# A change to a kernel

A Trainium2 kernel in raw Bass. Each change is traced through the code before it is run; then its result is given, and at the end why.

## The inputs

The reference program's inputs, by name, type and shape:

~~~text
x: float32 [128, 128, 2048]
itok_B_0_15: int32 [128]
itok_B_8_3872: int32 [128]
L0_cond_weights: float32 [16, 128, 128]
L1_cond_log_dt: float32 [128]
L1_cond_C: float32 [128, 64, 2]
L1_cond_log_A_real: float32 [128, 64]
L1_cond_A_imag: float32 [128, 64]
L1_cond_D: float32 [128]
~~~

## The kernel

This version passes the check below. Parts that the changes do not touch are left out, as marked.

~~~python
import concourse.bass as bass
from concourse import mybir
from contextlib import ExitStack
B, H, T = 128, 128, 2048
P = 128
N = 64
NCOND = 16
CHUNK = 256
NSEG = 2
SEG = T // NSEG
NCH = SEG // CHUNK
NBLK = SEG // P
BANK = 512
NQ = SEG // BANK
SLOTS = 4
GROUPS = H // SLOTS
AHEAD = 4
ROWS_FIRST = B + AHEAD
SETUP = 2, 4, 19, 20, 28, 29
ROW_GROUPS = (B - AHEAD) // SLOTS
PAD = 1024
PIECE = 256
COPIES = 16
KROW = P + CHUNK
ROUND = 12582912.0
LOG2E = 1.4426950408889634
LN2 = (0.693359375, -2.12194440e-4)
TWO_PI = (6.28125, 1.9350051879882812e-3, 3.019915981956752e-7)
INV_2PI = 0.15915494309189535
SIN_SCALE = 6.283185
EXP_POLY = [1 / 5040, 1 / 720, 1 / 120, 1 / 24, 1 / 6, 0.5, 1.0, 1.0]
HIGH, LOW = 17, 16
NEXP = HIGH + LOW
NTRIG = 2 * NEXP
COL_P1, COL_P2, COL_Q1, COL_Q2 = 0, HIGH, 2 * HIGH, 2 * HIGH + LOW
COL_M, COL_R, COL_DP = NTRIG, NTRIG + 2, NTRIG + 4
NCOL = NTRIG + 5
HS = 16
C_EYE, C_SWAP, C_ONES, C_TAU, C_OFF, C_EXP, C_DELTA = 0, 128, 256, 384, 384 + NTRIG, 384 + 2 * NTRIG, 384 + 2 * NTRIG + NEXP
NCONST = C_DELTA + CHUNK
def s4d_program(nc, x, cond, length, weights, log_dt, c_in, log_a_real, a_imag, d_in, const_in, out):
    fp32, fp32r, int32, uint8 = mybir.dt.float32, mybir.dt.float32r, mybir.dt.int32, mybir.dt.uint8
    ALU = mybir.AluOpType
    ACT = mybir.ActivationFunctionType
    x1_dram = [nc.dram_tensor(f"x1_scratch{i}", (B, H * SEG + PAD), fp32, kind="Internal").ap() for i in range(NSEG)]
    k_dram = nc.dram_tensor("k_scratch", (H, COPIES, 3 * KROW), fp32, kind="Internal").ap()
    b_dram = nc.dram_tensor("b_scratch", (H, P, 4 * P), fp32, kind="Internal").ap()
    edge_dram = nc.dram_tensor("edge_scratch", (H, P, B), fp32, kind="Internal").ap()
    ctx = ExitStack()
    with ctx:
        def sb(name, shape, dt=fp32):
            return ctx.enter_context(nc.sbuf_tensor(name, shape, dt))
        def sem(name):
            return ctx.enter_context(nc.semaphore(name))
        decay = sb("decay", [P, H, NEXP])
        decay_cols = decay[:, :, :].rearrange("p h k -> p (h k)")
        tile = [decay_cols[:, i * SEG:(i + 1) * SEG] for i in range(SLOTS)]
        row_x = [sb(f"row_x{i}", [P, SEG]) for i in range(SLOTS)]
        row_y = [sb(f"row_y{i}", [P, SEG]) for i in range(SLOTS)]
        u_hi = [sb(f"u_hi{i}", [P, NBLK, B], fp32r) for i in range(2)]
        u_lo = [sb(f"u_lo{i}", [P, NBLK, B], fp32r) for i in range(2)]
        u_odd = [sb(f"u_odd{i}", [P, NBLK // 2, B]) for i in range(2)]
        w_all = sb("w_all", [P, NCOND, P])
        w_sel = [sb(f"w_sel{i}", [P, P]) for i in range(SLOTS)]
        const = sb("const", [P, NCONST])
        eye, swap = const[:, C_EYE:C_EYE + P], const[:, C_SWAP:C_SWAP + P]
        tau, off = const[:, C_TAU:C_TAU + NTRIG], const[:, C_OFF:C_OFF + NTRIG]
        tau_exp, delta = const[:, C_EXP:C_EXP + NEXP], const[:, C_DELTA:C_DELTA + CHUNK]
        cond_sb = sb("cond_sb", [1, NSEG * B], int32)
        len_i = sb("len_i", [P, 1], int32)
        len_f = sb("len_f", [P, 1])
        step_i = decay_cols[:, 0:T].bitcast(int32)
        mask = sb("mask", [P, T], uint8)
        table = sb("table", [P, H, NCOL])
        par = [sb(f"par{i}", [P, NCOL]) for i in range(SLOTS)]
        outer = sb("outer", [P, 2, CHUNK])
        e_mat = [sb(f"e_mat{i}", [P, CHUNK]) for i in range(SLOTS)]
        e_hi = [sb(f"e_hi{i}", [P, CHUNK], fp32r) for i in range(SLOTS)]
        e_lo = [sb(f"e_lo{i}", [P, CHUNK], fp32r) for i in range(SLOTS)]
        halves = sb("halves", [P, N])
        m_mat = [sb(f"m_mat{i}", [P, P]) for i in range(2)]
# ... lines 82 to 85 left out
        b_hi, b_lo = [b[:, 0, :, :] for b in b_mat], [b[:, 1, :, :] for b in b_mat]
        k_rows = [sb(f"k_rows{i}", [COPIES, 3, KROW]) for i in range(2)]
        toep = [sb(f"toep{i}", [P, P]) for i in range(SLOTS)]
        t_hi = [sb(f"t_hi{i}", [P, CHUNK], fp32r) for i in range(SLOTS)]
        t_lo = [sb(f"t_lo{i}", [P, CHUNK], fp32r) for i in range(SLOTS)]
        state = [sb(f"state{i}", [P, P]) for i in range(NCH)]
        edge = [sb(f"edge{i}", [P, P]) for i in range(2)]
        s_hi = [sb(f"s_hi{i}", [P, P], fp32r) for i in range(NCH)]
        s_lo = [sb(f"s_lo{i}", [P, P], fp32r) for i in range(NCH)]
        set_up = ctx.enter_context(ExitStack())
        def early(name, shape):
            return set_up.enter_context(nc.sbuf_tensor(name, shape, fp32))
# ... lines 98 to 111 left out
        set_up.close()
        x_hi = [sb(f"x_hi{i}", [P, SEG], fp32r) for i in range(2)]
        x_lo = [sb(f"x_lo{i}", [P, SEG], fp32r) for i in range(2)]
        w_hi = [sb(f"w_hi{i}", [P, P], fp32r) for i in range(2)]
        w_lo = [sb(f"w_lo{i}", [P, P], fp32r) for i in range(2)]
        bank = [ctx.enter_context(nc.psum_tensor(f"bank{i}", [P, BANK], fp32)) for i in range(8)]
        y_bank, t_bank, s_bank, gen_bank, row_bank = bank[0:2], bank[2:4], bank[4:6], bank[6], bank[7]
        b_part = gen_bank[:, 0:CHUNK].rearrange("p (a n) -> p a n", a=2)
        k_part = gen_bank[:, CHUNK:2 * CHUNK]
        consts_in = sem("consts_in")
        pads_zeroed = sem("pads_zeroed")
        x_loaded = [sem(f"x_loaded{i}") for i in range(SLOTS)]
        w_in = sem("w_in")
        w_ready = sem("w_ready")
        w_picked = sem("w_picked")
        x1_stored = [sem(f"x1_stored{i}") for i in range(SLOTS)]
        row_halved = sem("row_halved")
        row_split = sem("row_split")
        row_made = sem("row_made")
        row_taken = sem("row_taken")
        dve_step = sem("dve_step")
        pool_step = sem("pool_step")
        steps_made = sem("steps_made")
        base_arg = sem("base_arg")
        base_trig = sem("base_trig")
        base_done = sem("base_done")
        turned_done = sem("turned_done")
# ... lines 139 to 147 left out
        gen_made = sem("gen_made")
        b_half = sem("b_half")
# ... lines 150 to 153 left out
        e_split = sem("e_split")
        k_made = sem("k_made")
        k_half = sem("k_half")
        k_ready = sem("k_ready")
        ck_split = sem("ck_split")
# ... lines 159 to 188 left out
        def row_groups(eng, group, *setup):
            group(0)
            for first, last, share in zip((1,) + SETUP, SETUP + (GROUPS,), setup + (None,)):
                with eng.Fori(first, last) as g:
                    group(g)
                if share:
                    share()
            for g in range(GROUPS, ROWS_FIRST // SLOTS):
                group(g)
        def channel_groups(eng, group):
            group(0, 0, True)
            with eng.Fori(1, ROW_GROUPS - 1) as g:
                group(g, 0, True)
            group(ROW_GROUPS - 1, 0, True)
            for g in range(ROW_GROUPS, GROUPS):
                group(g, 0, False)
            with eng.Fori(GROUPS, NSEG * GROUPS - 1) as g:
                group(g, 1, False)
            group(NSEG * GROUPS - 1, 1, False)
        def later(g, j, seg, d):
            k, gd = g * SLOTS + (j + d), g + (j + d) // SLOTS
            if isinstance(g, int):
                if k >= NSEG * H:
                    return None
                seg = k // H
            return seg, k, gd
        def states_before(seg, k):
            return k * NCH if seg == 0 else k * (NCH - 1) + H
        def splits_before(seg, k):
            return k * (NCH - 1) if seg == 0 else k * NCH - H
        def mats_before(seg, k):
            return k * 2 if seg == 0 else k + H
        def e_before(seg, k):
            return k * 3
        block = ctx.enter_context(nc.Block())
        NSETUP = 7
        @block.sync
        def _(sp):
            sp.dma_start(const[:, :], const_in).then_inc(w_in, 16)
            sp.dma_start(w_all[:, :, :], weights.rearrange("k c d -> c k d")).then_inc(w_in, 16)
            for dst, src in ((cond_sb[:, 0:B], cond.rearrange("(a b) -> a b", a=1)),
                             (cond_sb[:, B:2 * B], cond.rearrange("(a b) -> a b", a=1)),
# ... lines 231 to 235 left out
            def load_row(n, j, seg, b):
                if not (isinstance(n, int) and n < SLOTS):
                    sp.wait_ge(row_made, n * NQ - (SLOTS - 1) * NQ)
                sp.dma_start(row_x[j][:, :], x[bass.ds(b, 1), :, seg * SEG:(seg + 1) * SEG].rearrange("a c t -> (a c) t")).then_inc(x_loaded[j], 16)
            def rows(g, seg):
                for j in range(SLOTS):
                    n = g * SLOTS + j
                    load_row(n, j, seg, n if seg == 0 else n - B)
            def load_x1(seg, k, j, gd):
                if isinstance(k, int) and k % H == 0:
                    for i in range(SLOTS):
                        sp.wait_ge(x1_stored[i], 16 * (B // SLOTS) * (seg + 1))
                if not (isinstance(k, int) and k < SLOTS):
                    sp.wait_ge(x2_stored[j], gd * 16)
                sp.dma_start(tile[j], x1_dram[seg][:, bass.ds(k * SEG - seg * H * SEG, SEG)]).then_inc(x1_loaded[j], 16)
            def store_kernel(k, j):
                i = j % 2
                sp.wait_ge(k_ready, k + 1)
                sp.dma_start(k_dram[bass.ds(k, 1), :, :].rearrange("a s w -> (a s) w"), k_rows[i][:, :, :].rearrange("s n w -> s (n w)")).then_inc(k_stored[i], 16)
            def load_toeplitz(seg, k, j, gd):
                if seg == 0:
                    sp.wait_ge(k_stored[j % 2], gd * 32 + (j // 2 + 1) * 16)
                else:
                    sp.wait_ge(y_made, k * NQ - 3 * NQ)
                row = k_dram[bass.ds(k - seg * H, 1), 0:1, 0:1]
                for n, dst, first in ((1, t_hi[j][:, :].bitcast(fp32), 0), (2, t_lo[j][:, :].bitcast(fp32), 0), (0, toep[j][:, :], P)):
                    skewed = bass.AP(row.tensor, row.offset + (n * KROW + first), [[3 * KROW + P // COPIES, COPIES], [1, P // COPIES], [1, CHUNK - first]])
                    sp.dma_start(dst, skewed).then_inc(toep_loaded[j], 16)
            def store_x2(seg, k, j):
                sp.wait_ge(y_taken, k * NQ + NQ)
                sp.dma_start(out[:, bass.ds(k - seg * H, 1), seg * SEG:(seg + 1) * SEG].rearrange("b a t -> b (a t)"), tile[j]).then_inc(x2_stored[j], 16)
            def load_edge(k, j):
                i = j % 2
                if isinstance(k, int) and k < H + 2:
                    sp.wait_ge(edge_saved[i], 16 * (H // 2))
                else:
                    sp.wait_ge(y_made, k * NQ - NQ)
                sp.dma_start(edge[i][:, :], edge_dram[bass.ds(k - H, 1), :, :].rearrange("a n b -> (a n) b")).then_inc(edge_loaded[i], 16)
            def store_b(k, j):
                sp.wait_ge(b_ready, k + 1)
                sp.dma_start(b_dram[bass.ds(k, 1), :, :].rearrange("a s n -> (a s) n"), b_mat[j][:, :, :, :].bitcast(fp32).rearrange("s h a n -> s (h a n)")).then_inc(b_stored[j], 16)
            def load_b(k, j):
                if isinstance(k, int) and k < H + SLOTS:
                    sp.wait_ge(b_stored[j], 16 * GROUPS)
                sp.wait_ge(y_made, k * NQ - 3 * NQ)
                sp.dma_start(b_mat[j][:, :, :, :].bitcast(fp32).rearrange("s h a n -> s (h a n)"), b_dram[bass.ds(k - H, 1), :, :].rearrange("a s n -> (a s) n")).then_inc(b_loaded[j], 16)
            rows(0, 0)
            with sp.Fori(1, SETUP[-1] + 1) as g:
                rows(g, 0)
            sp.wait_ge(pads_zeroed, 2)
            for k in range(2):
                store_kernel(k, k)
                store_b(k, k)
            with sp.Fori(SETUP[-1] + 1, GROUPS) as g:
                rows(g, 0)
# ... lines 291 to 294 left out
            for k in range(2):
                load_x1(0, k, k, 0)
            for n in range(ROWS_FIRST, ROWS_FIRST + 3):
                load_row(n, n % SLOTS, 1, n - B)
            def channels(g, seg, with_rows):
                for j in range(SLOTS):
                    k = g * SLOTS + j
                    after, then, third = (later(g, j, seg, d) for d in (1, 2, 3))
                    j1, j2, j3 = ((j + d) % SLOTS for d in (1, 2, 3))
                    if then:
                        load_x1(then[0], then[1], j2, then[2])
                    if after and after[0] == 0:
                        load_toeplitz(0, k + 1, j1, after[2])
                    if then and then[0] == 1:
                        load_toeplitz(1, k + 2, j2, then[2])
                    if third and third[0] == 1:
                        load_b(k + 3, j3)
                    if with_rows and not (isinstance(g, int) and k + 3 >= B - AHEAD):
                        load_row(k + ROWS_FIRST + 3, j3, 1, k + AHEAD + 3)
                    if then and then[0] == 0:
                        store_kernel(k + 2, j2)
                        store_b(k + 2, j2)
                    if seg == 0:
                        sp.wait_ge(s_ready, states_before(0, k) + NCH)
                        sp.dma_start(edge_dram[bass.ds(k, 1), :, :].rearrange("a n b -> (a n) b"), edge[j % 2][:, :]).then_inc(edge_saved[j % 2], 16)
                    if then and then[0] == 1:
                        load_edge(k + 2, j2)
                    store_x2(seg, k, j)
            channel_groups(sp, channels)
            for j in range(SLOTS):
                sp.wait_ge(x2_stored[j], 16 * NSEG * GROUPS)
        @block.gpsimd
        def _(pool):
            done = [0]
            def link(ins):
                done[0] += 1
                ins.then_inc(pool_step, 1)
                pool.wait_ge(pool_step, done[0])
            for i in range(2):
                pool.memset(k_rows[i][:, :, CHUNK:KROW], 0.0).then_inc(pads_zeroed, 1)
            pool.iota(step_i, [[1, T]], base=0, channel_multiplier=0).then_inc(steps_made, 1)
            pool.wait_ge(turned_kept, 2)
            pool.wait_ge(consts_in, 16 * (NSETUP + 1))
            pool.wait_ge(w_in, 32)
            def bc(ap, k):
                return ap.unsqueeze(2).to_broadcast([P, HS, k])
# ... lines 341 to 362 left out
            def make_e(seg, k, j):
# ... lines 364 to 366 left out
                if seg == 0:
                    pool.tensor_copy(ck[j % 2][:, :], ck_all[:, bass.ds(k, 1), :].rearrange("p a n -> p (a n)"))
                pool.tensor_copy(par[j][:, :], table[:, bass.ds(k - seg * H, 1), :].rearrange("p a k -> p (a k)")).then_inc(par_ready, 1)
                pool.wait_ge(par_ready, k + 1)
                for n, (p0, q0) in enumerate(((COL_P1, COL_Q1), (COL_P2, COL_Q2))):
# ... lines 372 to 375 left out
                pool.wait_ge(e_ready, e_before(seg, k) + 2)
                pool.tensor_tensor(e_mat[j][:, :], outer[:, 0, CHUNK - 1::-1], outer[:, 1, CHUNK - 1::-1], ALU.add).then_inc(e_ready, 1)
            for k in range(SLOTS):
                if k:
# ... lines 380 to 385 left out
            def split_row(m, j):
                i = j % 2
                pool.wait_ge(row_halved, m + 1)
                pool.tensor_tensor(w_lo[i][:, :], w_sel[j][:, :], w_hi[i][:, :].bitcast(fp32), ALU.subtract)
                for at in range(0, SEG, PIECE):
                    cols = slice(at, at + PIECE)
                    last = pool.tensor_tensor(x_lo[i][:, cols], row_x[j][:, cols], x_hi[i][:, cols].bitcast(fp32), ALU.subtract)
                last.then_inc(row_split, 1)
            for m in range(2):
                split_row(m, m)
            def channels(g, with_rows):
                for j in range(SLOTS):
                    make_e(0, g * SLOTS + j, j)
                    if with_rows or j < 2:
                        split_row(g * SLOTS + (j - 2), (j + 2) % SLOTS)
# ... lines 401 to 408 left out
        def _(act):
            def base_sines():
                act.wait_ge(base_arg, 1)
                nc.scalar.activation(trig_out[:, :, :], trig_arg[:, :, :], ACT.Sin, scale=SIN_SCALE).then_inc(base_trig, 1)
            def pick_w(n, j):
                if isinstance(n, int) and n == 0:
                    act.wait_ge(w_ready, 1)
                if not (isinstance(n, int) and n < SLOTS):
                    act.wait_ge(row_made, n * NQ - (SLOTS - 1) * NQ)
                which = act.value_load(cond_sb[0:1, bass.ds(n, 1)], min_val=0, max_val=NCOND - 1)
                nc.scalar.activation(w_sel[j][:, :], w_all[:, bass.ds(which, 1), :].rearrange("c k d -> c (k d)"), ACT.Copy).then_inc(w_picked, 1)
            def halve_x(m, j, q):
                i, n, cols = j % 2, m + ROWS_FIRST, slice(q * BANK, (q + 1) * BANK)
                if q == 0:
                    act.wait_ge(x_loaded[j], n * 4 + (16 - j * 4))
                ins = nc.scalar.activation(x_hi[i][:, cols], row_x[j][:, cols], ACT.Copy)
                if q == NQ - 1:
                    ins.then_inc(row_halved, 1)
            def halve_w(m, j):
                n = m + ROWS_FIRST
                act.wait_ge(row_made, n * NQ - NQ)
                which = act.value_load(cond_sb[0:1, bass.ds(n, 1)], min_val=0, max_val=NCOND - 1)
                w = w_all[:, bass.ds(which, 1), :].rearrange("c k d -> c (k d)")
                nc.scalar.activation(w_sel[j][:, :], w, ACT.Copy)
                nc.scalar.activation(w_hi[j % 2][:, :], w, ACT.Copy)
            def take_row(n, j, q, from_bank):
                if q == 0 and not (isinstance(n, int) and n < SLOTS):
                    act.wait_ge(x1_stored[j], n * 4 - j * 4)
                act.wait_ge(row_made, n * NQ + (q + 1))
                nc.scalar.activation(row_y[j][:, q * BANK:(q + 1) * BANK], from_bank[:, :], ACT.Copy).then_inc(row_taken, 1)
            def store_row(n, j, seg, b):
                act.wait_ge(row_taken, n * NQ + NQ)
                act.dma_start(x1_dram[seg][bass.ds(b, 1), 0:H * SEG].rearrange("a (h t) -> (a h) t", t=SEG), row_y[j][:, :]).then_inc(x1_stored[j], 16)
            def rows(g):
                for j in range(SLOTS):
                    n = g * SLOTS + j
                    for q in range(NQ):
                        take_row(n, j, q, bank[(j % 2) * NQ + q])
                        if q == 0:
                            pick_w(n + 2, (j + 2) % SLOTS)
                    if isinstance(g, int) and g >= GROUPS:
                        store_row(n, j, 1, n - B)
                    else:
                        store_row(n, j, 0, n)
            def keep_parameters():
                act.wait_ge(turned_done, 5)
                for n, dst in enumerate((ar_t[:, :], f_t[:, :], table[:, :, COL_M], table[:, :, COL_M + 1])):
                    last = nc.scalar.activation(dst, bank[4][:, n * P:(n + 1) * P], ACT.Copy)
                last.then_inc(turned_kept, 1)
                nc.scalar.activation(ck_all[:, :, 0], bank[5][:, 0:P], ACT.Copy).then_inc(turned_kept, 1)
            def make_sines(half):
                act.wait_ge(sin_arg, H // HS)
                part = table[:, half * (H // 2):(half + 1) * (H // 2), 0:NTRIG]
                nc.scalar.activation(part, part, ACT.Sin, scale=SIN_SCALE).then_inc(sin_done, 1)
            def halve_k(k, j):
                act.wait_ge(k_made, k + 1)
                row = k_rows[j % 2]
                nc.scalar.activation(row[:, 1, 0:CHUNK].bitcast(fp32r), row[:, 0, 0:CHUNK], ACT.Copy).then_inc(k_half, 1)
            def keep_b(k, j):
                act.wait_ge(gen_made, k + 1)
                if not (isinstance(k, int) and k < SLOTS):
                    act.wait_ge(b_stored[j], k * 4 - j * 4)
                nc.scalar.activation(b_hi[j], b_part, ACT.Copy).then_inc(b_half, 1)
            def halve_e(seg, k, j):
                act.wait_ge(e_ready, e_before(seg, k) + 3)
                nc.scalar.activation(e_hi[j][:, :], e_mat[j][:, :], ACT.Copy).then_inc(e_half, 1)
            def first_matrices(k):
                for e in ((0, 1), (2,))[k]:
                    halve_e(0, e, e)
                halve_k(k, k)
                keep_b(k, k)
            act.wait_ge(consts_in, 16 * (NSETUP + 1))
            pick_w(0, 0)
            pick_w(1, 1)
            row_groups(act, rows, base_sines, keep_parameters, lambda: make_sines(0), lambda: make_sines(1), lambda: first_matrices(0), lambda: first_matrices(1))
            def keep_u(k, j, q):
                act.wait_ge(u_made, k * NQ + (q + 1))
                blocks = t_bank[q][:, :].rearrange("s (k b) -> s k b", b=B)
                nc.scalar.activation(u_odd[j % 2][:, 2 * q:2 * q + 2, :], blocks[:, 1::2, :], ACT.Copy)
                nc.scalar.activation(u_hi[j % 2][:, 4 * q:4 * q + 4, :], blocks, ACT.Copy).then_inc(u_half, 1)
            def keep_s(seg, k, j, c):
                made = states_before(seg, k) + c
                act.wait_ge(s_made, made)
                if c == NCH and not (isinstance(k, int) and k < 2):
                    act.wait_ge(edge_saved[j % 2], k * 8 - j % 2 * 8)
                dst = edge[j % 2] if c == NCH else state[c]
                nc.scalar.activation(dst[:, :], s_bank[j % 2][:, (c - 1) * P:c * P], ACT.Copy).then_inc(s_ready, 1)
                if c < NCH:
                    act.wait_ge(s_ready, made)
                    nc.scalar.activation(s_hi[c][:, :], state[c][:, :], ACT.Copy).then_inc(s_half, 1)
            def halve_edge(k, j, gd):
                act.wait_ge(edge_loaded[j % 2], gd * 32 + (j // 2 + 1) * 16 - 16 * H // 2)
                act.wait_ge(y_made, k * NQ)
                nc.scalar.activation(s_hi[0][:, :], edge[j % 2][:, :], ACT.Copy).then_inc(s_half, 1)
            for q in range(NQ):
                keep_u(0, 0, q)
# ... lines 505 to 507 left out
            def channels(g, seg, with_rows):
                for j in range(SLOTS):
                    k = g * SLOTS + j
                    j1, j2 = (j + 1) % SLOTS, (j + 2) % SLOTS
                    after, then, third = (later(g, j, seg, d) for d in (1, 2, 3))
                    if seg == 1:
                        halve_edge(k, j, g)
                    next_row = with_rows and not (isinstance(g, int) and k + 1 >= B - AHEAD)
                    keep_s(seg, k, j, 1)
                    if next_row:
                        halve_w(k + 1, j1)
                        halve_x(k + 1, j1, 0)
                    if after:
                        keep_u(k + 1, j1, 0)
                    keep_s(seg, k, j, 2)
                    if then and then[0] == 0:
                        halve_k(k + 2, j2)
                    if after:
                        keep_u(k + 1, j1, 1)
                    keep_s(seg, k, j, 3)
                    if then and then[0] == 0:
                        keep_b(k + 2, j2)
                    if with_rows:
                        take_row(k + ROWS_FIRST, j, 0, row_bank)
                    if next_row:
                        halve_x(k + 1, j1, 1)
                    if third:
                        halve_e(third[0], k + 3, (j + 3) % SLOTS)
                    if seg == 0:
                        keep_s(seg, k, j, NCH)
                    if with_rows:
                        take_row(k + ROWS_FIRST, j, 1, row_bank)
                        store_row(k + ROWS_FIRST, j, 1, k + AHEAD)
            channel_groups(act, channels)
        @block.vector
        def _(dve):
            done = [0]
            def link(ins):
                done[0] += 1
                ins.then_inc(dve_step, 1)
                dve.wait_ge(dve_step, done[0])
            v = nc.vector
            dve.wait_ge(w_in, 32)
            v.tensor_tensor(w_all[:, :, :], w_all[:, :, :], eye.unsqueeze(1).to_broadcast([P, NCOND, P]), ALU.add).then_inc(w_ready, 1)
            dve.wait_ge(consts_in, 16 * (NSETUP + 1))
            link(v.tensor_copy(len_f[:, :], len_i[:, :]))
            (are, ar, ai, k, r, t, er, xr, xi, nr, den, rd, qr, qi, c2r, c2i, lr, li, w0, w1, w2) = (base[:, n, :] for n in range(21))
# ... lines 555 to 572 left out
            exp_steps(v, link, er, e4[0:4], ex_i[:, 0:N])
            dve.wait_ge(base_trig, 1)
            link(v.tensor_tensor(xr, er, trig_out[:, 1, :], ALU.mult))
            link(v.tensor_tensor(xi, er, trig_out[:, 0, :], ALU.mult))
# ... lines 577 to 581 left out
            def complex_mult(o_re, o_im, a_re, a_im, b_re, b_im, conj=False):
                link(v.tensor_tensor(w0, a_re, b_re, ALU.mult))
                link(v.tensor_tensor(w1, a_im, b_im, ALU.mult))
                link(v.tensor_tensor(o_re, w0, w1, ALU.add if conj else ALU.subtract))
                link(v.tensor_tensor(w0, a_im, b_re, ALU.mult))
                link(v.tensor_tensor(w1, a_re, b_im, ALU.mult))
                link(v.tensor_tensor(o_im, w0, w1, ALU.subtract if conj else ALU.add))
# ... lines 589 to 595 left out
            for n, (one, two) in enumerate(((ar, ar), (trig_arg[:, 0, :], trig_arg[:, 0, :]), (lr, li), (li, lr), (c2r, c2i))):
# ... lines 597 to 601 left out
                else:
                    v.tensor_copy(turned[:, n, N:P], two).then_inc(base_done, 1)
            dve.wait_ge(steps_made, 1)
            link(v.tensor_scalar(mask[:, :], step_i, len_f[:, 0:1], None, ALU.is_lt))
            v.tensor_tensor(halves[:, :], eye[:, 0:N], swap[:, 0:N], ALU.add).then_inc(halves_made, 1)
            dve.wait_ge(turned_kept, 2)
            v.tensor_tensor(ck_all[:, :, 1], bank[5][:, 0:P], ck_all[:, :, 0].bitcast(fp32), ALU.subtract).then_inc(ck_split, 1)
            for q in range(H // HS):
# ... lines 610 to 612 left out
                exp_steps(v, link, decay_cols[:, q * HS * NEXP:(q + 1) * HS * NEXP], [e[:, :] for e in ex[0:4]], ex_i[:, :])
            dve.sem_inc(decay_done, 1)
            def mats(seg, k, j):
                i, p = j % 2, par[j]
                dve.wait_ge(par_ready, k + 1)
                if seg == 0 and not (isinstance(k, int) and k < 2):
                    dve.wait_ge(gen_made, k - 1)
                if not (isinstance(k, int) and k < 4):
                    dve.wait_ge(y_made, k * NQ - 3 * NQ)
                def pairs(dst, col):
                    return v.tensor_tensor(dst[:, :].rearrange("p (a n) -> p a n", a=2), halves[:, :].unsqueeze(1).to_broadcast([P, 2, N]),
                                           p[:, col:col + 2].unsqueeze(2).to_broadcast([P, 2, N]), ALU.mult)
                pairs(r_mat[j], COL_R).then_inc(mats_ready, 1)
                if seg == 0:
                    pairs(m_mat[i], COL_M).then_inc(mats_ready, 1)
            def keep_k(k, j):
                i = j % 2
                dve.wait_ge(gen_made, k + 1)
                if not (isinstance(k, int) and k < 2):
                    dve.wait_ge(k_stored[i], k * 8 - i * 8)
                v.scalar_tensor_tensor(k_rows[i][:, 0, 0:CHUNK], delta[0:COPIES, CHUNK - 1::-1], par[j][0:COPIES, COL_DP:COL_DP + 1],
                                       k_part[0:COPIES, :], ALU.mult, ALU.add).then_inc(k_made, 1)
            def split_k(k, j):
                row = k_rows[j % 2]
                dve.wait_ge(k_half, k + 1)
                v.tensor_tensor(row[:, 2, 0:CHUNK].bitcast(fp32r), row[:, 0, 0:CHUNK], row[:, 1, 0:CHUNK], ALU.subtract).then_inc(k_ready, 1)
            def split_b(k, j):
                dve.wait_ge(b_half, k + 1)
                v.tensor_tensor(b_lo[j], b_part, b_hi[j].bitcast(fp32), ALU.subtract).then_inc(b_ready, 1)
            def split_e(k, j):
                dve.wait_ge(e_half, k + 1)
                v.tensor_tensor(e_lo[j][:, :], e_mat[j][:, :], e_hi[j][:, :].bitcast(fp32), ALU.subtract).then_inc(e_split, 1)
            def split_u(k, j, q):
                dve.wait_ge(u_half, k * NQ + (q + 1))
                blocks = slice(4 * q, 4 * q + 4)
                v.tensor_tensor(u_lo[j % 2][:, blocks, :], t_bank[q][:, :].rearrange("s (k b) -> s k b", b=B),
                                u_hi[j % 2][:, blocks, :].bitcast(fp32), ALU.subtract).then_inc(u_ready, 1)
            def split_s(seg, k, j, c):
                dve.wait_ge(s_half, splits_before(seg, k) + (c + seg))
                whole = edge[j % 2] if c == 0 else state[c]
                v.tensor_tensor(s_lo[c][:, :], whole[:, :], s_hi[c][:, :].bitcast(fp32), ALU.subtract).then_inc(s_split, 1)
            def take_y(seg, k, j, q):
                dve.wait_ge(y_made, k * NQ + (q + 1))
                dve.sem_inc(y_seen, 1)
                cols = slice(q * BANK, (q + 1) * BANK)
                v.copy_predicated(tile[j][:, cols], mask[:, seg * SEG + q * BANK:seg * SEG + (q + 1) * BANK], y_bank[q][:, :]).then_inc(y_taken, 1)
            dve.wait_ge(pads_zeroed, 2)
            for k in range(2):
                mats(0, k, k)
                split_e(k, k)
            for k in range(2):
                keep_k(k, k)
                split_k(k, k)
                split_b(k, k)
                if k == 0:
                    mats(0, 2, 2)
                    split_e(2, 2)
            for q in range(NQ):
                split_u(0, 0, q)
            def channels(g, seg, with_rows):
                for j in range(SLOTS):
                    k = g * SLOTS + j
                    j1, j2 = (j + 1) % SLOTS, (j + 2) % SLOTS
                    after, then = later(g, j, seg, 1), later(g, j, seg, 2)
                    if seg == 1:
                        split_s(seg, k, j, 0)
                    split_s(seg, k, j, 1)
                    third = later(g, j, seg, 3)
                    if third:
                        mats(third[0], k + 3, (j + 3) % SLOTS)
                    if after:
                        split_u(k + 1, j1, 0)
                    if then and then[0] == 0:
                        keep_k(k + 2, j2)
                    split_s(seg, k, j, 2)
                    if then and then[0] == 0:
                        split_k(k + 2, j2)
                    if after:
                        split_u(k + 1, j1, 1)
                    split_s(seg, k, j, 3)
                    take_y(seg, k, j, 0)
                    if then and then[0] == 0:
                        split_b(k + 2, j2)
                    if third:
                        split_e(k + 3, (j + 3) % SLOTS)
                    take_y(seg, k, j, 1)
            channel_groups(dve, channels)
        @block.tensor
        def _(pe):
            mm = nc.tensor.matmul
            pe.wait_ge(w_in, 32)
            def turn_parameters():
                pe.wait_ge(base_done, 1)
                for n in range(5):
                    nc.tensor.transpose(bank[4 + n // 4][:, (n % 4) * P:(n % 4 + 1) * P], turned[:, n, :], eye).then_inc(turned_done, 1)
            def row_product(n, j, q, to_bank):
                if q == 0:
                    pe.wait_ge(x_loaded[j], n * 4 + (16 - j * 4))
                    pe.wait_ge(w_picked, n + 1)
                if not (isinstance(n, int) and n < 2):
                    pe.wait_ge(row_taken, n * NQ + (q + 1 - 2 * NQ))
                mm(to_bank[:, :], w_sel[j][:, :], row_x[j][:, q * BANK:(q + 1) * BANK], start=True, stop=True).then_inc(row_made, 1)
            def rows(g):
                for j in range(SLOTS):
                    for q in range(NQ):
                        row_product(g * SLOTS + j, j, q, bank[(j % 2) * NQ + q])
            def turn(k, j, q):
                if not (isinstance(k, int) and k == 0):
                    pe.wait_ge(u_ready, k * NQ + (q - 1))
                for n in range(4):
                    at = (4 * q + n) * P
                    ins = nc.tensor.transpose(t_bank[q][:, n * P:(n + 1) * P], tile[j][:, at:at + P], eye)
                ins.then_inc(u_made, 1)
            def make_mats(k, j):
                i = j % 2
                pe.wait_ge(e_ready, e_before(0, k) + 3)
                pe.wait_ge(mats_ready, mats_before(0, k) + 2)
                pe.wait_ge(e_split, k + 1)
                if not (isinstance(k, int) and k == 0):
                    pe.wait_ge(b_ready, k)
                split_mm(k_part, ck[i][:, 0:1].to_broadcast([P, P]), ck[i][:, 1:2].to_broadcast([P, P]), e_hi[j][:, :], e_lo[j][:, :], start=True, stop=True)
                for p in range(2):
                    ins = mm(b_part[:, p, :], e_mat[j][:, p * P:(p + 1) * P], m_mat[i][:, :], start=True, stop=True)
                ins.then_inc(gen_made, 1)
            def split_mm(to, w_hi, w_lo, m_hi, m_lo, start, stop):
                mm(to, w_hi, m_hi, start=start, stop=False, skip_group_check=True)
                mm(to, w_hi, m_lo, start=False, stop=False, skip_group_check=True)
                return mm(to, w_lo, m_hi, start=False, stop=stop, skip_group_check=True)
            def row_in_parts(m, j, q):
                i, cols = j % 2, slice(q * BANK, (q + 1) * BANK)
                if q == 0:
                    pe.wait_ge(row_split, m + 1)
                pe.wait_ge(row_taken, m * NQ + (ROWS_FIRST * NQ + q))
                split_mm(row_bank[:, :], w_hi[i][:, :], w_lo[i][:, :], x_hi[i][:, cols], x_lo[i][:, cols], start=True, stop=True).then_inc(row_made, 1)
            def drive(seg, k, j):
                i, n = j % 2, NCH - seg
                if seg == 0:
                    pe.wait_ge(b_ready, k + 1)
                else:
                    pe.wait_ge(b_loaded[j], k * 4 + (16 - j * 4 - 4 * H))
                pe.wait_ge(u_ready, k * NQ + NQ)
                if not (isinstance(k, int) and k < 2):
                    pe.wait_ge(s_ready, states_before(seg, k - 1))
                u = [a[i][:, :, :].rearrange("s (c p) b -> s c p b", p=2)[:, 0:n, :, :] for a in (u_hi, u_lo)]
                for p in range(2):
                    ins = split_mm(s_bank[i][:, 0:n * P], b_hi[j][:, p, :], b_lo[j][:, p, :], u[0][:, :, p, :], u[1][:, :, p, :],
                                   start=(p == 0), stop=(p == 1))
                if seg == 0:
                    ins.then_inc(s_made, 1)
            def advance(seg, k, j, c):
                if c == 0:
                    pe.wait_ge(edge_loaded[j % 2], k * 8 + (16 - j % 2 * 8 - 8 * H))
                    whole = edge[j % 2]
                else:
                    pe.wait_ge(s_ready, states_before(seg, k) + c)
                    whole = state[c]
                mm(s_bank[j % 2][:, c * P:(c + 1) * P], r_mat[j][:, :], whole[:, :], start=False, stop=True, skip_group_check=True).then_inc(s_made, 1)
            def chunk_columns(c):
                return y_bank[c // 2][:, (c % 2) * CHUNK:(c % 2 + 1) * CHUNK]
            def from_chunk(k, j, c):
                i, y = j % 2, chunk_columns(c)
                split_mm(y, u_hi[i][:, 2 * c, :], u_lo[i][:, 2 * c, :], t_hi[j][:, CHUNK - 1::-1], t_lo[j][:, CHUNK - 1::-1], start=(c % 2 == 0), stop=False)
                mm(y[:, P:CHUNK], u_odd[i][:, c, :], toep[j][:, P - 1::-1], start=False, stop=True, skip_group_check=True)
            def from_state(seg, k, j, c):
                pe.wait_ge(s_split, splits_before(seg, k) + (c + seg))
                ins = split_mm(chunk_columns(c), s_hi[c][:, :], s_lo[c][:, :], e_hi[j][:, CHUNK - 1::-1], e_lo[j][:, CHUNK - 1::-1], start=False, stop=True)
                if c % 2:
                    ins.then_inc(y_made, 1)
            def channels(g, seg, with_rows):
                for j in range(SLOTS):
                    k = g * SLOTS + j
                    j1, j2 = (j + 1) % SLOTS, (j + 2) % SLOTS
                    after, then = later(g, j, seg, 1), later(g, j, seg, 2)
                    drive(seg, k, j)
                    if seg == 1:
                        pe.wait_ge(mats_ready, mats_before(1, k) + 1)
                    pe.wait_ge(toep_loaded[j], k * 12 + (48 - j * 12))
                    pe.wait_ge(e_split, k + 1)
                    for c in range(NCH):
                        if c >= 1 - seg and c < NCH - seg:
                            advance(seg, k, j, c)
                        if c % 2 == 0 and not (isinstance(k, int) and k == 0):
                            pe.wait_ge(y_taken, k * NQ + (c // 2 - 1))
                        from_chunk(k, j, c)
                        if c - 1 >= 1 - seg:
                            from_state(seg, k, j, c - 1)
                        if c == 0 and after:
                            pe.wait_ge(x1_loaded[j1], after[2] * 16 + 16)
                            for q in range(NQ):
                                turn(k + 1, j1, q)
                        if c == 0 and then and then[0] == 0:
                            make_mats(k + 2, j2)
                        if with_rows and c % 2:
                            row_in_parts(k, j, c // 2)
                    from_state(seg, k, j, NCH - 1)
            row_groups(pe, rows, None, turn_parameters, None, None, lambda: make_mats(0, 0), lambda: make_mats(1, 1))
            pe.wait_ge(turned_kept, 2)
            pe.wait_ge(row_taken, ROWS_FIRST * NQ)
            pe.wait_ge(x1_loaded[0], 16)
            for q in range(NQ):
                turn(0, 0, q)
            channel_groups(pe, channels)
_INS = ["x", "itok_B_0_15", "itok_B_8_3872", "L0_cond_weights", "L1_cond_log_dt", "L1_cond_C",
        "L1_cond_log_A_real", "L1_cond_A_imag", "L1_cond_D"]
def _constants(np):
    c = np.zeros((P, NCONST), np.float32)
    rows = np.arange(P)
    c[rows, C_EYE + rows] = 1.0
    c[rows, C_SWAP + (rows + N) % P] = 1.0
    c[:, C_ONES:C_ONES + P] = 1.0
    high, low = 16.0 * np.arange(HIGH), np.arange(LOW)
    c[:, C_TAU:C_TAU + NTRIG] = np.concatenate([high, high, low, low])
# ... lines 825 to 830 left out
def kernel(**inputs):
# ... lines 832 to 836 left out
    for name, a in [(n, np.ascontiguousarray(inputs[n])) for n in _INS] + [("constants", _constants(np))]:
        arrays[f"in_{name}"] = a
        args.append(nc.dram_tensor(f"in_{name}", a.shape, mybir.dt.from_np(a.dtype), kind="ExternalInput").ap())
    out = nc.dram_tensor("out_0", (B, H, T), mybir.dt.float32, kind="ExternalOutput").ap()
# ... lines 841 to 844 left out
~~~

## The check

Each version is built for the chip and then run in the instruction-level simulator with its race detector on. The run must end, and the outputs must be finite and agree with the reference within bounds. A version can fail by a data race, a semaphore race, a deadlock, NaN or inf, wrong values, a read of memory that it has not written, or a refusal by the build. The simulator fills memory that was never written with NaN and refuses most reads of bytes that still belong to an earlier tile.

## Change 1, to the kernel above

~~~diff
--- before.py
+++ after.py
@@ -52,6 +52,9 @@
             return ctx.enter_context(nc.sbuf_tensor(name, shape, dt))
         def sem(name):
             return ctx.enter_context(nc.semaphore(name))
+        views = ExitStack()
+        tile_r = [views.enter_context(nc.sbuf_tensor(f"tile_r{i}", [P, SEG], fp32r)) for i in range(SLOTS)]
+        views.close()
         decay = sb("decay", [P, H, NEXP])
         decay_cols = decay[:, :, :].rearrange("p h k -> p (h k)")
         tile = [decay_cols[:, i * SEG:(i + 1) * SEG] for i in range(SLOTS)]
@@ -66,6 +69,7 @@
         eye, swap = const[:, C_EYE:C_EYE + P], const[:, C_SWAP:C_SWAP + P]
         tau, off = const[:, C_TAU:C_TAU + NTRIG], const[:, C_OFF:C_OFF + NTRIG]
         tau_exp, delta = const[:, C_EXP:C_EXP + NEXP], const[:, C_DELTA:C_DELTA + CHUNK]
+        eye_r = sb("eye_r", [P, P], fp32r)
         cond_sb = sb("cond_sb", [1, NSEG * B], int32)
         len_i = sb("len_i", [P, 1], int32)
         len_f = sb("len_f", [P, 1])
@@ -123,6 +127,7 @@
         x_loaded = [sem(f"x_loaded{i}") for i in range(SLOTS)]
         w_in = sem("w_in")
         w_ready = sem("w_ready")
+        eye_made = sem("eye_made")
         w_picked = sem("w_picked")
         x1_stored = [sem(f"x1_stored{i}") for i in range(SLOTS)]
         row_halved = sem("row_halved")
@@ -304,6 +309,8 @@
                     if then:
                         load_x1(then[0], then[1], j2, then[2])
                     if after and after[0] == 0:
+                        if not (isinstance(k, int) and k == 0):
+                            store_b(k + 1, j1)
                         load_toeplitz(0, k + 1, j1, after[2])
                     if then and then[0] == 1:
                         load_toeplitz(1, k + 2, j2, then[2])
@@ -313,7 +320,6 @@
                         load_row(k + ROWS_FIRST + 3, j3, 1, k + AHEAD + 3)
                     if then and then[0] == 0:
                         store_kernel(k + 2, j2)
-                        store_b(k + 2, j2)
                     if seg == 0:
                         sp.wait_ge(s_ready, states_before(0, k) + NCH)
                         sp.dma_start(edge_dram[bass.ds(k, 1), :, :].rearrange("a n b -> (a n) b"), edge[j % 2][:, :]).then_inc(edge_saved[j % 2], 16)
@@ -426,8 +432,8 @@
                     ins.then_inc(row_halved, 1)
             def halve_w(m, j):
                 n = m + ROWS_FIRST
+                which = act.value_load(cond_sb[0:1, bass.ds(n, 1)], min_val=0, max_val=NCOND - 1)
                 act.wait_ge(row_made, n * NQ - NQ)
-                which = act.value_load(cond_sb[0:1, bass.ds(n, 1)], min_val=0, max_val=NCOND - 1)
                 w = w_all[:, bass.ds(which, 1), :].rearrange("c k d -> c (k d)")
                 nc.scalar.activation(w_sel[j][:, :], w, ACT.Copy)
                 nc.scalar.activation(w_hi[j % 2][:, :], w, ACT.Copy)
@@ -460,12 +466,9 @@
                 act.wait_ge(sin_arg, H // HS)
                 part = table[:, half * (H // 2):(half + 1) * (H // 2), 0:NTRIG]
                 nc.scalar.activation(part, part, ACT.Sin, scale=SIN_SCALE).then_inc(sin_done, 1)
-            def halve_k(k, j):
-                act.wait_ge(k_made, k + 1)
-                row = k_rows[j % 2]
-                nc.scalar.activation(row[:, 1, 0:CHUNK].bitcast(fp32r), row[:, 0, 0:CHUNK], ACT.Copy).then_inc(k_half, 1)
             def keep_b(k, j):
                 act.wait_ge(gen_made, k + 1)
+                act.wait_ge(k_made, k + 1)
                 if not (isinstance(k, int) and k < SLOTS):
                     act.wait_ge(b_stored[j], k * 4 - j * 4)
                 nc.scalar.activation(b_hi[j], b_part, ACT.Copy).then_inc(b_half, 1)
@@ -475,9 +478,10 @@
             def first_matrices(k):
                 for e in ((0, 1), (2,))[k]:
                     halve_e(0, e, e)
-                halve_k(k, k)
                 keep_b(k, k)
             act.wait_ge(consts_in, 16 * (NSETUP + 1))
+            act.wait_ge(w_in, 32)
+            nc.scalar.activation(eye_r[:, :], eye, ACT.Copy).then_inc(eye_made, 1)
             pick_w(0, 0)
             pick_w(1, 1)
             row_groups(act, rows, base_sines, keep_parameters, lambda: make_sines(0), lambda: make_sines(1), lambda: first_matrices(0), lambda: first_matrices(1))
@@ -520,17 +524,15 @@
                     if after:
                         keep_u(k + 1, j1, 0)
                     keep_s(seg, k, j, 2)
-                    if then and then[0] == 0:
-                        halve_k(k + 2, j2)
                     if after:
                         keep_u(k + 1, j1, 1)
                     keep_s(seg, k, j, 3)
-                    if then and then[0] == 0:
-                        keep_b(k + 2, j2)
                     if with_rows:
                         take_row(k + ROWS_FIRST, j, 0, row_bank)
                     if next_row:
                         halve_x(k + 1, j1, 1)
+                    if then and then[0] == 0:
+                        keep_b(k + 2, j2)
                     if third:
                         halve_e(third[0], k + 3, (j + 3) % SLOTS)
                     if seg == 0:
@@ -632,6 +634,10 @@
                     dve.wait_ge(k_stored[i], k * 8 - i * 8)
                 v.scalar_tensor_tensor(k_rows[i][:, 0, 0:CHUNK], delta[0:COPIES, CHUNK - 1::-1], par[j][0:COPIES, COL_DP:COL_DP + 1],
                                        k_part[0:COPIES, :], ALU.mult, ALU.add).then_inc(k_made, 1)
+            def halve_k(k, j):
+                row = k_rows[j % 2]
+                dve.wait_ge(k_made, k + 1)
+                v.tensor_copy(row[:, 1, 0:CHUNK].bitcast(fp32r), row[:, 0, 0:CHUNK]).then_inc(k_half, 1)
             def split_k(k, j):
                 row = k_rows[j % 2]
                 dve.wait_ge(k_half, k + 1)
@@ -662,6 +668,7 @@
                 split_e(k, k)
             for k in range(2):
                 keep_k(k, k)
+                halve_k(k, k)
                 split_k(k, k)
                 split_b(k, k)
                 if k == 0:
@@ -686,9 +693,11 @@
                         keep_k(k + 2, j2)
                     split_s(seg, k, j, 2)
                     if then and then[0] == 0:
-                        split_k(k + 2, j2)
+                        halve_k(k + 2, j2)
                     if after:
                         split_u(k + 1, j1, 1)
+                    if then and then[0] == 0:
+                        split_k(k + 2, j2)
                     split_s(seg, k, j, 3)
                     take_y(seg, k, j, 0)
                     if then and then[0] == 0:
@@ -721,7 +730,7 @@
                     pe.wait_ge(u_ready, k * NQ + (q - 1))
                 for n in range(4):
                     at = (4 * q + n) * P
-                    ins = nc.tensor.transpose(t_bank[q][:, n * P:(n + 1) * P], tile[j][:, at:at + P], eye)
+                    ins = nc.tensor.transpose(t_bank[q][:, n * P:(n + 1) * P].bitcast(fp32r), tile_r[j][:, at:at + P], eye_r[:, :])
                 ins.then_inc(u_made, 1)
             def make_mats(k, j):
                 i = j % 2
@@ -809,6 +818,7 @@
             pe.wait_ge(turned_kept, 2)
             pe.wait_ge(row_taken, ROWS_FIRST * NQ)
             pe.wait_ge(x1_loaded[0], 16)
+            pe.wait_ge(eye_made, 1)
             for q in range(NQ):
                 turn(0, 0, q)
             channel_groups(pe, channels)
~~~

### Trace

**Step 1, the diff in order.**
- `tile_r`: four [128, 1024] fp32r tensors, opened and closed in `views` just before `decay` is allocated.
- `eye_r`: [128, 128] fp32r, 512 B per partition. `eye_made`: a new semaphore.
- SP: `store_b(k + 2)` becomes `store_b(k + 1)`, skipped at k = 0 and placed before `load_toeplitz(0, k + 1)`. Touches `b_mat`, `b_ready`, `b_stored`.
- ACT `halve_w`: `value_load` goes above the `row_made` wait.
- ACT `halve_k` removed. `keep_b` gains `wait_ge(k_made, k + 1)` and moves behind `take_row` 0 and `halve_x` 1.
- ACT prologue: waits `w_in` 32, writes `eye_r`, increments `eye_made`.
- DVE: new `halve_k` writes `k_rows[:, 1]`. `split_k` moves behind `split_u(k + 1, j1, 1)`.
- PE `turn`: reads `tile_r` and `eye_r`, writes `t_bank` as fp32r, after a wait on `eye_made`.

**Step 2, where tile_r lies.** Does `tile_r[j]` name the bytes of `tile[j]`? Each tensor takes 1024 × 4 = 4096 B, so the four cover offsets 0 to 16383 from the base. After `views.close()`, `decay` takes 128 × 33 × 4 = 16896 B. If the freed base is used again, `decay` starts there, and `tile[i] = decay_cols[:, i * SEG:...]` starts at 4096·i, equal to `tile_r[i]`. The passing kernel's `set_up.close()` shows scoped release followed by allocation, but not the exact address. The Trainium skill does not say how the allocator places tensors. Being the first allocations at one base, a stack order gives an exact match. The residual doubt is the builder's view of a closed tensor.

**Step 3, who writes those bytes before PE reads.** `load_x1` writes `tile[j]` and increments `x1_loaded[j]` by 16. PE waits `x1_loaded[0]` ≥ 16 before turn 0. For k = 1, `after[2]*16+16` = 16 on slot 1; for k = 5, gd = 1 gives 32. These are full DMA completions, and the Trainium skill's DMA page makes the full count the sign that data has landed. `take_y(k + 1)` overwrites the tile only after `y_made` of k + 1, a later PE increment than its turn, and matmuls complete in program order. Reads through the other name are ordered by address.

**Step 4, operands of the transpose.** Input, identity and output are all fp32r, four bytes wide. The PSUM page of the Trainium skill says transposes write the input dtype uncast, so the full fp32 bits should reach `t_bank`; `keep_u` then rounds to `u_hi` and `split_u` takes the remainder. If the fp32r path rounded instead, `u_lo` would be zero and precision would drop. The skill does not settle that for fp32r by name, so a small risk of F or H stays. Each transpose writes 128 columns of one bank, 512 B, with four per bank, and nothing accumulates there.

**Step 5, eye_r.** `eye` lies in `const`, whose DMA increments `w_in`; both DMAs give 32, and ACT waits 32 before reading. 1.0 and 0.0 are exact in any rounding. ACT increments `eye_made` on the copy itself; PE waits 1 before its first `turn`. `turn_parameters` still uses `eye` with fp32 `turned`. The write is closed by `pe.wait_ge(eye_made, 1)`.

**Step 6, space.** Printed late tensors plus plausible left-out ones come to about 192 KiB, well under 208 KiB, and growth is 512 B. The early scratch is left out, so no exact total is formed.

**Step 7, store_b coverage.** The prologue stores 0 and 1. Iteration 0 skips; iteration 1 stores 2; iteration 60 stores 61; iteration 126 stores 127; at 127 `after[0]` is 1. In the loop for g = 1..29, k is not an int, so every trip stores. Each of 128 channels is stored once, and slot totals reach 16·32 = 512.

**Step 8, does the later store starve anybody?** `keep_b(k + 2)` waits for the store of k − 2, now issued in SP iteration k − 3. For k = 10: `keep_b(12)` needs `b_stored[0]` ≥ 48, the stores of 0, 4, 8; SP issues store 8 in iteration 7. SP gets there after `store_x2` of 6, which needs nothing from ACT iteration 10. `store_b(8)` needs `b_ready` 9, from DVE iteration 6, placed before `take_y(6, 1)`, for which SP has already waited. For `load_b`: channel 128 at iteration 125 needs store 124, issued at 123; channel 131 at iteration 128 needs store 127, issued at 126. No cycle there.

**Step 9, gen_bank.** `k_part` and `b_part` share bank 6. Can ACT's `keep_b` meet DVE's `keep_k` in it? The removed `halve_k` carried the `k_made` wait that kept them apart, and a different-engine overlap in one bank is a collision. The new line `act.wait_ge(k_made, k + 1)` in `keep_b` restores it. `split_b` waits `b_half`; the next `make_mats` waits `b_ready` k. The chain PE, DVE, ACT, DVE, PE is complete.

**Step 10, halve_k on DVE.** `keep_k` increments `k_made`; `halve_k` waits k + 1, writes row 1 and increments `k_half`; `split_k` waits k + 1. Same-engine read-after-write needs a semaphore and has one each time. Overwriting row 1 while an old store reads it is covered by `k_stored[i]` in the preceding `keep_k`: at channel 4 it asks 32, two stores on parity 0. `store_kernel` waits `k_ready`. The fp32r output of a DVE write already occurs in `split_k`; SBUF operands on 16 partitions are legal.

**Step 11, deadlock through the new orders.** ACT iteration k: `take_row` 0 needs PE's `row_in_parts(k, j, 0)` at c = 1. That needs `row_split` k + 1, fed by halving in ACT iteration k − 1, and `s_split` for state 1. PE's `make_mats(k + 2)` at c = 0 needs `b_ready` k + 2, from DVE iteration k − 1, fed by `keep_b(k + 1)` in ACT iteration k − 1. PE reaches c = 2 and 3 using `keep_s` 2 and 3, both ahead of `keep_b`. DVE meets `split_b(k + 2)` after `take_y(k, 0)`, needing PE c = 2 only. `split_k` behind `split_u(k + 1, 1)` needs `keep_u(k + 1, 1)`, which ACT issues before anything that waits on `k_ready`. In the setup, `keep_b(0)` waits `k_made` 1, and DVE's `keep_k(0)` needs only `gen_made` 1 and its earlier mats and splits, `halve_e` 0 and 1 being ahead of `keep_b(0)`. Progress holds.

**Step 12, halve_w.** `cond_sb` is loaded once and ACT has waited for `consts_in`; n is at most 127. The writes of `w_sel` still follow the `row_made` wait.

**Step 13, left-out lines.** `make_e` is partly left out, so its waits before reusing `par` and `ck` cannot be checked in full.

**Step 14, weighing.** No ordering fault appears. The riskiest access is PE's read of the closed `tile_r`, ordered by `pe.wait_ge(x1_loaded[j1], after[2] * 16 + 16)` and matched in address by allocation order. Remaining doubt is a build refusal, or rounding in the fp32r transpose. The forecast is a pass.

Verdict before the run: it passes the check (chance of passing: 79 in 100).

### Result

The version passed the check. It also gave the right result on a Trainium2 chip.

## Why change 1 passed

A near version failed with a data race:

~~~text
PsumBankConflict: PSUM bank conflict (core 0): Activation READ(bank6) and the earlier DVE READ(bank6) both use PSUM bank 6, partitions 0-31, and nothing orders them: the earlier instruction is DVE instruction #294 and engine Activation is only synchronized with DVE instructions through #290.
[cut]
~~~

From that version to this one:

~~~diff
--- before.py
+++ after.py
@@ -469,4 +469,5 @@
             def keep_b(k, j):
                 act.wait_ge(gen_made, k + 1)
+                act.wait_ge(k_made, k + 1)
                 if not (isinstance(k, int) and k < SLOTS):
                     act.wait_ge(b_stored[j], k * 4 - j * 4)
~~~

The easiest place to break was PSUM bank 6. `gen_bank` holds both `b_part` and `k_part`. After `gen_made`, DVE reads `k_part` in `keep_k`, and Activation reads `b_part` in `keep_b`; they use different columns of the same bank.

In the kernel before the change, Activation's `halve_k` ran before `keep_b` and waited for `k_made`, so `keep_k` was finished first. The change moves `halve_k` to DVE, and that wait leaves Activation's queue. The line `act.wait_ge(k_made, k + 1)` in `keep_b` puts it back. Afterwards `b_half` orders DVE's `split_b` behind `keep_b`, and `b_ready` orders the next `make_mats` behind `split_b`.

The near version lacks only that line. Its message names an Activation READ and a DVE READ of bank 6, partitions 0-31, with nothing to order them. The pair is likely `keep_b` and `keep_k`, whose 16 partitions lie in that quadrant; the message names no function. The deciding rule is stated by the message and by the Trainium skill's PSUM page: two engines must not use one bank and quadrant at once, two reads included.

The trace in hindsight. The forecast was right. Step 9 decided it: it saw that the removed `halve_k` carried the `k_made` wait and that `keep_b` has it again.

Step 11 is false in "That needs `row_split` k + 1 ... and `s_split` for state 1". Rows run with segment 0 only, where `from_state` of state 1 is issued at c = 2. Before `row_in_parts` at c = 1, `advance` waits for `s_ready` instead.

Step 12 is false in "n is at most 127". In `halve_w`, n = m + 132 and m reaches 123, so n reaches 255, inside the 256 entries of `cond_sb`.

Steps 2 and 4 left address matching, build acceptance and precision of the fp32r transpose open; the passing run and the right result on the chip settle them for this kernel. Step 6 guessed at left-out tensors, and step 13 left `make_e` open.

To carry over. When a block moves from one engine to another, list the waits it carried for later instructions on its old engine, and check that accesses to a shared PSUM bank are still ordered, even when both only read different columns.
